# Softmax denominators of the last head group: transposing, inverting and spreading them over the head rows at the end of the kernel

A Trainium2 kernel in raw Bass, reviewed for correctness before it was run.

## The reference

~~~python
import numpy as np
import jax
import jax.numpy as jnp
def _softmax(x, axis=-1):
    return jax.nn.softmax(x, axis=axis)
def _gelu(x):
    return jax.nn.gelu(x, approximate=True)
def _silu(x):
    return jax.nn.silu(x)
def _sigmoid(x):
    return jax.nn.sigmoid(x)
def _layernorm(x, axis=-1, eps=1e-05):
    m = jnp.mean(x, axis=axis, keepdims=True)
    v = jnp.var(x, axis=axis, keepdims=True)
    return (x - m) / jnp.sqrt(v + eps)
def _scatter_add(tgt, idx, src, axis=0):
    return tgt.at[idx].add(src)
def _segment_sum(src, seg, n):
    return jax.ops.segment_sum(src, seg, n)
kernel_name = 'mk_xattn_seq_d1_seqx_r4_61881b'
def setup_inputs(seed: int=0):
    np.random.seed(seed)
    _w = jnp.asarray
    def _rec_inputs():
        import jax
        import jax.numpy as jnp
        _rk = jax.random.key(seed)
        x = -0.000296 + 1 * jax.random.normal(jax.random.fold_in(_rk, 1), (8, 512, 320), jnp.float32)
        _lenS = 512 - jax.random.randint(jax.random.fold_in(_rk, 7), (8,), 0, max(1, 512 // 4) + 1, jnp.int32)
        _lenS2 = 1601 - jax.random.randint(jax.random.fold_in(_rk, 8), (8,), 0, max(1, 1601 // 4) + 1, jnp.int32)
        _ctx_2048P = jax.random.normal(jax.random.fold_in(_rk, 11), (8, 16, 512), jnp.float32)
        _ctx_2048c = jax.random.dirichlet(jax.random.fold_in(_rk, 511), 0.3 * jnp.ones((16,), jnp.float32), (8, 1601))
        _ctx_2048t = jnp.einsum('bsk,bkd->bsd', _ctx_2048c, _ctx_2048P)
        _ctx_2048t = _ctx_2048t * jax.lax.rsqrt(jnp.mean(jnp.square(_ctx_2048t)) + 1e-12) * 0.953939
        ctx_2048 = 0.00118529 + 0.99962 * (_ctx_2048t + 0.3 * jax.random.normal(jax.random.fold_in(_rk, 611), (8, 1601, 512), jnp.float32))
        fside_Bx4x4_0 = jax.random.uniform(jax.random.fold_in(_rk, 12), (8, 4, 4), jnp.float32, 0.0, 0.981965)
        return (x, ctx_2048, fside_Bx4x4_0)
    x, ctx_2048, fside_Bx4x4_0 = _rec_inputs()
    def _L0_xattn_setup():
        import jax, jax.numpy as jnp
        import numpy as np
        HEADS = 20
        NUM_IP_TOKENS = 4
        NUM_DUMMY_TOKENS = 4
        IP_SCALE = 1.0
        ASPECT_RATIO = 1.0
        NEG = -10000.0
        def _grid_hw(seq_len, aspect_ratio):
            width = int((seq_len / aspect_ratio) ** 0.5)
            height = seq_len // width
            while width * height != seq_len:
                if width * height < seq_len:
                    width += 1
                else:
                    width -= 1
                height = seq_len // width
            return (height, width)
        def _sdpa(q, k, v, mask=None):
            dh = q.shape[-1]
            scores = jnp.einsum('bhqd,bhkd->bhqk', q, k) / jnp.sqrt(jnp.asarray(dh, q.dtype))
            if mask is not None:
                scores = scores + mask
            probs = jax.nn.softmax(scores, axis=-1)
            return jnp.einsum('bhqk,bhkd->bhqd', probs, v)
        def _split_heads(x, heads):
            b, l, d = x.shape
            return x.reshape(b, l, heads, d // heads).transpose(0, 2, 1, 3)
        def _merge_heads(x):
            b, h, l, dh = x.shape
            return x.transpose(0, 2, 1, 3).reshape(b, l, h * dh)
        def _ip_mask(bbox, batch_size, seq_len, dtype):
            M = bbox.shape[1]
            height, width = _grid_hw(seq_len, ASPECT_RATIO)
            x = jnp.linspace(0.0, 1.0, width, dtype=dtype)
            y = jnp.linspace(0.0, 1.0, height, dtype=dtype)
            yg, xg = jnp.meshgrid(y, x, indexing='ij')
            xg = xg.reshape(-1)
            yg = yg.reshape(-1)
            x1, y1, x2, y2 = (bbox[..., 0:1], bbox[..., 1:2], bbox[..., 2:3], bbox[..., 3:4])
            inside = (xg >= x1) & (xg <= x2) & (yg >= y1) & (yg <= y2)
            ip_mask = jnp.where(inside, 0.0, NEG).astype(dtype)
            ip_mask = jnp.transpose(ip_mask, (0, 2, 1))[:, None]
            ip_mask = jnp.repeat(ip_mask, NUM_IP_TOKENS // M, axis=-1)
            dummy = jnp.where(jnp.any(inside, axis=1), NEG, 0.0).astype(dtype)
            dummy = jnp.repeat(dummy[:, None, :, None], NUM_DUMMY_TOKENS, axis=-1)
            return jnp.concatenate([dummy, ip_mask], axis=-1)
        key = jax.random.key(seed)
        ks = jax.random.split(key, 12)
        B, S, D, C = (4, 1024, 320, 512)
        text_len, M = (77, 4)
        hidden_states = jax.random.normal(ks[0], (B, S, D), jnp.float32)
        encoder_hidden_states = jax.random.normal(ks[1], (B, text_len + NUM_IP_TOKENS + NUM_DUMMY_TOKENS, C), jnp.float32)
        p1 = jax.random.uniform(ks[2], (B, M, 2), jnp.float32)
        p2 = jax.random.uniform(ks[3], (B, M, 2), jnp.float32)
        bbox = jnp.concatenate([jnp.minimum(p1, p2), jnp.maximum(p1, p2)], axis=-1)
        s = 0.02
        w_q = jax.random.normal(ks[4], (D, D), jnp.float32) * s
        w_k = jax.random.normal(ks[5], (C, D), jnp.float32) * s
        w_v = jax.random.normal(ks[6], (C, D), jnp.float32) * s
        w_k_ip = jax.random.normal(ks[7], (C, D), jnp.float32) * s
        w_v_ip = jax.random.normal(ks[8], (C, D), jnp.float32) * s
        w_out = jax.random.normal(ks[9], (D, D), jnp.float32) * s
        b_out = jnp.zeros((D,), jnp.float32)
        return {'hidden_states': hidden_states, 'encoder_hidden_states': encoder_hidden_states, 'bbox': bbox, 'w_q': w_q, 'w_k': w_k, 'w_v': w_v, 'w_k_ip': w_k_ip, 'w_v_ip': w_v_ip, 'w_out': w_out, 'b_out': b_out}
    _L0_xattn_all = _L0_xattn_setup()
    _L0_xattn_in = {k: v for k, v in _L0_xattn_all.items() if k in ('w_q', 'w_k', 'w_v', 'w_k_ip', 'w_v_ip', 'w_out', 'b_out')}
    del _L0_xattn_all
    return {'x': x, 'ctx_2048': ctx_2048, 'fside_Bx4x4_0': fside_Bx4x4_0, 'L0_xattn_w_q': _L0_xattn_in['w_q'], 'L0_xattn_w_k': _L0_xattn_in['w_k'], 'L0_xattn_w_v': _L0_xattn_in['w_v'], 'L0_xattn_w_k_ip': _L0_xattn_in['w_k_ip'], 'L0_xattn_w_v_ip': _L0_xattn_in['w_v_ip'], 'L0_xattn_w_out': _L0_xattn_in['w_out'], 'L0_xattn_b_out': _L0_xattn_in['b_out']}
def reference(x, ctx_2048, fside_Bx4x4_0, L0_xattn_w_q, L0_xattn_w_k, L0_xattn_w_v, L0_xattn_w_k_ip, L0_xattn_w_v_ip, L0_xattn_w_out, L0_xattn_b_out):
    import jax
    import jax.numpy as jnp
    def _L0_xattn_ref(hidden_states, encoder_hidden_states, bbox, w_q, w_k, w_v, w_k_ip, w_v_ip, w_out, b_out):
        import jax, jax.numpy as jnp
        import numpy as np
        HEADS = 20
        NUM_IP_TOKENS = 4
        NUM_DUMMY_TOKENS = 4
        IP_SCALE = 1.0
        ASPECT_RATIO = 1.0
        NEG = -10000.0
        def _grid_hw(seq_len, aspect_ratio):
            width = int((seq_len / aspect_ratio) ** 0.5)
            height = seq_len // width
            while width * height != seq_len:
                if width * height < seq_len:
                    width += 1
                else:
                    width -= 1
                height = seq_len // width
            return (height, width)
        def _sdpa(q, k, v, mask=None):
            dh = q.shape[-1]
            scores = jnp.einsum('bhqd,bhkd->bhqk', q, k) / jnp.sqrt(jnp.asarray(dh, q.dtype))
            if mask is not None:
                scores = scores + mask
            probs = jax.nn.softmax(scores, axis=-1)
            return jnp.einsum('bhqk,bhkd->bhqd', probs, v)
        def _split_heads(x, heads):
            b, l, d = x.shape
            return x.reshape(b, l, heads, d // heads).transpose(0, 2, 1, 3)
        def _merge_heads(x):
            b, h, l, dh = x.shape
            return x.transpose(0, 2, 1, 3).reshape(b, l, h * dh)
        def _ip_mask(bbox, batch_size, seq_len, dtype):
            M = bbox.shape[1]
            height, width = _grid_hw(seq_len, ASPECT_RATIO)
            x = jnp.linspace(0.0, 1.0, width, dtype=dtype)
            y = jnp.linspace(0.0, 1.0, height, dtype=dtype)
            yg, xg = jnp.meshgrid(y, x, indexing='ij')
            xg = xg.reshape(-1)
            yg = yg.reshape(-1)
            x1, y1, x2, y2 = (bbox[..., 0:1], bbox[..., 1:2], bbox[..., 2:3], bbox[..., 3:4])
            inside = (xg >= x1) & (xg <= x2) & (yg >= y1) & (yg <= y2)
            ip_mask = jnp.where(inside, 0.0, NEG).astype(dtype)
            ip_mask = jnp.transpose(ip_mask, (0, 2, 1))[:, None]
            ip_mask = jnp.repeat(ip_mask, NUM_IP_TOKENS // M, axis=-1)
            dummy = jnp.where(jnp.any(inside, axis=1), NEG, 0.0).astype(dtype)
            dummy = jnp.repeat(dummy[:, None, :, None], NUM_DUMMY_TOKENS, axis=-1)
            return jnp.concatenate([dummy, ip_mask], axis=-1)
        B, S, D = hidden_states.shape
        residual = hidden_states
        end_pos = encoder_hidden_states.shape[1] - (NUM_IP_TOKENS + NUM_DUMMY_TOKENS)
        text = encoder_hidden_states[:, :end_pos]
        ip_h = encoder_hidden_states[:, end_pos:]
        q = _split_heads(hidden_states @ w_q, HEADS)
        k = _split_heads(text @ w_k, HEADS)
        v = _split_heads(text @ w_v, HEADS)
        out_text = _sdpa(q, k, v)
        out_text = _merge_heads(out_text)
        mask_ip = _ip_mask(bbox, B, S, hidden_states.dtype)
        k_ip = _split_heads(ip_h @ w_k_ip, HEADS)
        v_ip = _split_heads(ip_h @ w_v_ip, HEADS)
        out_ip = _merge_heads(_sdpa(q, k_ip, v_ip, mask=mask_ip))
        out = out_text + IP_SCALE * out_ip
        out = out @ w_out + b_out
        out = out + residual
        return out
    x = _L0_xattn_ref(x, ctx_2048, fside_Bx4x4_0, L0_xattn_w_q, L0_xattn_w_k, L0_xattn_w_v, L0_xattn_w_k_ip, L0_xattn_w_v_ip, L0_xattn_w_out, L0_xattn_b_out)
    return x
_drawn_inputs = setup_inputs
def setup_inputs(seed=0):
    import zlib
    import numpy as np
    out = dict(_drawn_inputs(seed))
    spreads = {'L0_xattn_b_out': (0.0, 0.1)}
    factors = {'L0_xattn_w_q': 5.496, 'L0_xattn_w_k': 8.0, 'L0_xattn_w_k_ip': 6.088}
    for name, (base, spread) in spreads.items():
        noise = np.random.default_rng([zlib.crc32(name.encode()), seed]).standard_normal(out[name].shape)
        drawn = base * np.exp(spread * noise) if base else spread * noise
        out[name] = jnp.asarray(drawn.astype(out[name].dtype))
    for name, factor in factors.items():
        out[name] = (out[name] * factor).astype(out[name].dtype)
    return out
~~~

## The kernel before

This version passed the check below.

Parts that the change does not touch are left out, as marked.

~~~python
import numpy as np
import concourse.bass as bass
from concourse import mybir
from contextlib import ExitStack
FP32 = mybir.dt.float32
F32R = mybir.dt.float32r
ALU = mybir.AluOpType
ACT = mybir.ActivationFunctionType
AX = mybir.AxisListType
B, S, D, C = 8, 512, 320, 512
HEADS, DH = 20, 16
TOKENS = 1601
IPT = 8
TEXT = TOKENS - IPT
KEYS = 1600
GH = 4
NG = HEADS // GH
GR = GH * DH
CT = C // 128
QT = S // 128
FULL = KEYS // 128
TAIL = KEYS - FULL * 128
TAILV = TEXT - FULL * 128
KT = FULL + 1
HALF = KEYS // 2
CHUNK = HALF // 2
QHALF = S // 2
VW = DH + 1
WITH_AGAIN = TEXT + 1
REST = WITH_AGAIN - KEYS // 512 * 512
WITH_IP = REST + IPT
IN_BANK = 512 // WITH_IP
PARTS = 2
STACK = 3 * DH
ROWS = STACK + PARTS
SIDES = 2
SIDE = 128 // SIDES
HEADS_IN_TURN = (2, 0, 3, 1)
RING = 3
EXPS = FULL * GH + GH // 2
BLOCKS = (0, 0, 1)
Q_BLOCKS = (0, 1, 0)
LOADS = SIDES * (len(BLOCKS) + len(Q_BLOCKS))
TAIL_LOADS = SIDES * len(BLOCKS)
BANKS = 3
VISITS = FULL * GH // BANKS + 1
ROUNDS = VISITS
LEAD = 3
CHUNKS = FULL // 4
WIDE = 512
PAIRS = GH // SIDES * QT
NEGS = SIDES * PARTS * PAIRS
PROB_RING = 3
V_RING = 18
SCALE = float(DH) ** -0.5
NEG = -10000.0
GRID_W, GRID_H = 32, 16
V_EARLY = 9
V_FIRST = 11
PV_AT = {0: FULL, 2: 0, 3: 1, 4: 2, 6: 3, 7: 4, 8: 5, 10: 6, 11: 7, 12: 8, 14: 9, 15: 10, 16: 11}
NEG_AT = 14
BLOCK = 32
TURNED = HEADS * IPT // BLOCK
IP_LOADS = 128 // BLOCK * TURNED
# ... lines 65 to 125 left out
SPLITS = tuple((("Q", g + 2), ("K", g + 3, 0), ("K", g + 3, 1)) for g in range(NG))
LAST_RING = 4
LAST_OUT = {3: ((1, 3),), 4: ((1, 2), (1, 0)), 5: ((2, 3),), 6: ((2, 2), (2, 0)), 7: ((3, 3),), 8: ((3, 2), (3, 0)),
            9: ((1, 1),), 10: ((2, 1),), 11: ((3, 1),)}
EARLY_CHUNKS, LATE_CHUNK = (3, 2, 0), 1
TURN_AT = ((3, 6), (3, 7), (3, 8), (3, 9))
INVERT_AT = 4
SOFTMAX_AT = ((2, 15), (2, 16), (3, 0), (3, 3), (3, 4), (3, 5))
IP_EXP_AT = (3, 1)
# ... lines 135 to 144 left out
ALL = (0, 4, 4)
HALVES = ((0, 2, 4), (2, 4, 4))
PRO_PLAN = [(p, ALL, 0) for p in (("K", 0, 0), ("K", 1, 0), ("K", 0, 1))] + [(("Q", 0), (0, 3, 3), 0), (("K", 1, 1), ALL, 0)]
PRO_PLAN += [(p, ALL, 0) for p in (("V", 0), ("V", 1), ("KIP",), ("V", 2))] + [(("Q", 1), (0, 3, 3), 0)]
TWO_PLACES = len(PRO_PLAN)
# ... lines 150 to 154 left out
PRO_ROUNDS = [(0, r) for r in range(1, ROUNDS)] + [(0, 0)] + [(1, r) for r in range(LEAD)]
SECOND_HALF = SIDES * CHUNKS * QT // BANKS + 1
PRO = [piece for piece, turn, _ in PRO_PLAN if begins(turn)]
PRO_ORDER = {p: n for n, p in enumerate(PRO)}
FIRST_WORK = len(work_order(True, False))
LOOP_WORK = len(work_order(False, False))
# ... lines 161 to 170 left out
def cross_attention(nc, x, x_t, ctx_t, ctx_ip_t, boxes, grid, own_k_rows, own_v_rows, ident, w_q, w_k, w_v, w_k_ip, w_v_ip,
                    w_out, b_out, out):
    scratch_k = nc.dram_tensor("scratch_k", (RING, PARTS, GR, KEYS), FP32, kind="Internal").ap()
    scratch_q = nc.dram_tensor("scratch_q", (RING, PARTS, GR, S), FP32, kind="Internal").ap()
    scratch_r = nc.dram_tensor("scratch_r", (GH, S), FP32, kind="Internal").ap()
    scratch_ip = nc.dram_tensor("scratch_ip", (PARTS, GR, NG * B * IPT), FP32, kind="Internal").ap()
    ctx = ExitStack()
    with ctx:
        def sb(name, shape, dt=FP32):
            return ctx.enter_context(nc.sbuf_tensor(name, shape, dt))
        def sem(name):
            return ctx.enter_context(nc.semaphore(name))
# ... lines 183 to 215 left out
        sums = sb("sums", [128, GH * S // 128])
        recips = sb("recips", [128, GH * S // 128])
        r_wide = sb("r_wide", [128, S])
        o_t = sb("o_t", [128, 4, S])
        vip = sb("vip", [128, 3, B * IPT])
        vip_own = sb("vip_own", [128, 3, 8, IPT])
        s_ip = sb("s_ip", [128, QT, HEADS * IPT])
        p_ip = sb("p_ip", [128, QT, HEADS * IPT])
        p_turned = sb("p_turned", [128, TURNED, QT, BLOCK])
        ip_max = sb("ip_max", [128, QT, HEADS])
        ip_sum = sb("ip_sum", [128, QT, HEADS])
        early = probs[:, :, :, :].rearrange("p a h n -> p (a h n)")
        wk_ip = early[:, 0:CT * D].rearrange("p (c n) -> p c n", c=CT)
        wv_ip = early[:, CT * D:2 * CT * D].rearrange("p (c n) -> p c n", c=CT)
        ctx_ip = early[:, 2 * CT * D:2 * CT * D + CT * B * IPT].rearrange("p (c n) -> p c n", c=CT)
        at_kip = 2 * CT * D + CT * B * IPT
        kip = early[0:GR, at_kip:at_kip + NG * B * IPT]
        kip_parts = early[0:GR, at_kip + NG * B * IPT:at_kip + (1 + PARTS) * NG * B * IPT].rearrange("p (a n) -> p a n", a=PARTS)
        exp_bank = ctx.enter_context(nc.psum_tensor("exp_bank", [128, BANKS, 512], FP32))
        max_bank = ctx.enter_context(nc.psum_tensor("max_bank", [128, BANKS, 512], FP32))
        pv_bank = ctx.enter_context(nc.psum_tensor("pv_bank", [128, 512], FP32))
        work_bank = ctx.enter_context(nc.psum_tensor("work_bank", [128, 512], FP32))
        weights_ip_loaded = sem("weights_ip_loaded")
        wv_ip_loaded = sem("wv_ip_loaded")
        head_loaded = sem("head_loaded")
        start_loaded = [sem(f"start_loaded{ct}") for ct in range(CT)]
        wq_loaded = sem("wq_loaded")
        wv_loaded = sem("wv_loaded")
        wout_loaded = sem("wout_loaded")
        wout_end_cleared = sem("wout_end_cleared")
        wout_end_loaded = sem("wout_end_loaded")
        spread_done = sem("spread_done")
        spread_inverted = sem("spread_inverted")
        consts_loaded = sem("consts_loaded")
        ctx_loaded = sem("ctx_loaded")
        x_loaded = sem("x_loaded")
        ctx_next_loaded = sem("ctx_next_loaded")
        x_next_loaded = sem("x_next_loaded")
        residual_loaded = sem("residual_loaded")
        cleared = sem("cleared")
        mask_step = sem("mask_step")
        stack_cleared = sem("stack_cleared")
        stack_end_cleared = sem("stack_end_cleared")
        k_copied = sem("k_copied")
        k_high = sem("k_high")
        k_split = sem("k_split")
        k_stored = sem("k_stored")
        q_step = sem("q_step")
        q_stored = sem("q_stored")
        stack_loaded = [sem(f"stack_loaded{slot}") for slot in range(RING)]
        tail_loaded = [sem(f"tail_loaded{slot}") for slot in range(RING)]
        scores_ready = sem("scores_ready")
        probs_ready = sem("probs_ready")
        pv_done = sem("pv_done")
        max_scores = sem("max_scores")
        max_taken = sem("max_taken")
        max_third_taken = sem("max_third_taken")
        neg_step = sem("neg_step")
        neg_loaded = sem("neg_loaded")
        ip_turned = sem("ip_turned")
        ip_packed = sem("ip_packed")
        o_read = sem("o_read")
        sums_loaded = sem("sums_loaded")
        recips_ready = sem("recips_ready")
        recips_stored = sem("recips_stored")
        r_wide_loaded = sem("r_wide_loaded")
        o_scaled = sem("o_scaled")
# ... lines 283 to 323 left out
        def _(sp):
# ... lines 325 to 364 left out
            def load_ip():
                sp.wait_ge(kip_stored, 16)
                for side in range(SIDES):
                    src = scratch_ip.rearrange("a (i s c) n -> s a i c n", s=SIDES, c=GH // SIDES)[side]
                    for block, part in enumerate(BLOCKS):
                        row = side * SIDE + block * DH
                        sp.dma_start(ip_stack[row:row + DH, :, :, :].rearrange("p c g n -> p c (g n)"), src[part]).then_inc(ip_stack_loaded, 16)
            def load_q(n, loaded):
                sp.wait_ge(q_stored, (n + 1) * 32)
# ... lines 374 to 383 left out
            def pack(group_no, g, out_done):
                sp.wait_ge(o_scaled, group_no + 1)
                if out_done is not None:
                    sp.wait_ge(work_full, out_done + 1)
                for h in range(GH):
                    row = (g % 2) * GR + h * DH
                    sp.dma_start(o_t[row:row + DH, g // 2, :], o_sum[h * 32:h * 32 + DH, :]).then_inc(o_packed, 16)
            def pack_ip(b):
                sp.wait_ge(ip_turned, (b + 1) * QT)
# ... lines 393 to 432 left out
            for h in range(GH):
                row = (NG - 1) * GR + h * DH
                sp.dma_start(wout_end[h * 32:h * 32 + DH, :], w_out[row:row + DH, :]).then_inc(wout_end_loaded, 16)
            store_k(2)
            def body(b, first, last):
# ... lines 438 to 474 left out
        def _(pe):
# ... lines 476 to 500 left out
            def v_piece(t, ct_range, place=work_bank):
                for ct in ct_range:
# ... lines 503 to 507 left out
                    else:
                        for side in range(SIDES):
                            for at, rows in strips(TAILV):
                                key, row = FULL * 128 + at, side * TAIL + at
                                last = nc.tensor.matmul(place[row:row + rows, 0:D // SIDES].rearrange("p (g n) -> p g n", g=NG),
                                                        ctxt[:, ct, key:key + rows],
                                                        wv[:, ct, :].rearrange("p (g s n) -> p s g n", g=NG, s=SIDES)[:, side, :, :],
                                                        start=(ct == 0), stop=(ct == CT - 1))
                if ct_range[-1] == CT - 1:
                    last.then_inc(work_full, 1)
            def ip_or_heads(k, t, at, rows):
                first = at // BLOCK * 128 + t * BLOCK if k == 3 else t * 128 + at
                return slice(first, first + rows)
            def out_piece(t, k_range, bank=work_bank[:, 0:D], k_end=3):
                for k in k_range:
                    deep = (128, 128, 97, 128)[k]
                    for at, rows in strips(128):
                        last = nc.tensor.matmul(bank[at:at + rows, :], o_t[0:deep, k, ip_or_heads(k, t, at, rows)],
                                                wout[0:deep, k, :], start=(k == 0), stop=(k == k_end))
                if k_range[-1] == k_end:
                    last.then_inc(work_full, 1)
            def out_early(t, k, place, start, stop):
                deep = slice(64, 97) if k == 2 else slice(0, 128)
                for at, rows in strips(128):
                    last = nc.tensor.matmul(place[at:at + rows, :], o_t[deep, k, ip_or_heads(k, t, at, rows)], wout[deep, k, :],
                                            start=start, stop=stop)
                if stop:
                    last.then_inc(work_full, 1)
            def out_end(t, place):
                for at, rows in strips(128):
                    last = nc.tensor.matmul(place[at:at + rows, :], o_sum[:, t * 128 + at:t * 128 + at + rows], wout_end[:, :],
                                            start=False, stop=True)
                last.then_inc(work_full, 1)
            def spread_sums():
                for h in range(GH):
                    row = h * 32 + DH
                    last = nc.tensor.matmul(exp_bank[h * 32:(h + 1) * 32, 0, :], ident_f[:, row:row + 1].to_broadcast([128, 32]),
                                            o_sum[:, :], start=True, stop=True)
                last.then_inc(spread_done, 1)
            def negative_piece(group_no):
                pe.wait_ge(neg_step, group_no * 3 + 3)
                nc.tensor.matmul(work_bank[0:NEGS, 0:128], neg_parts[:, :], ident_f[:, :], start=True, stop=True)\
                  .then_inc(work_full, 1)
            def work(b, piece, turn, first, last):
                number = lambda p: work_number(b, p, first, last)
                kind = piece[0]
                if begins(turn):
                    pe.wait_ge(work_empty, number(piece))
                if kind == "K":
                    k_piece(piece[1], piece[2], range(turn[0], turn[1]))
                elif kind == "Q":
                    if piece[1] == 5 and begins(turn):
                        pe.wait_ge(x_next_loaded, (b + 1) * 32)
                    q_piece(piece[1], range(turn[0], turn[1]))
                elif kind == "V":
                    if piece[1] == 0 and begins(turn):
                        pe.wait_ge(ctx_next_loaded, (b + 1) * CT * 16)
                    v_piece(piece[1], range(turn[0], turn[1]))
                elif kind == "OUT":
                    if piece[1] == 0 and begins(turn):
                        pe.wait_ge(o_packed, b * NG * 64)
                        pe.wait_ge(ip_packed, b * IP_LOADS * 16)
                    out_piece(piece[1], range(turn[0], turn[1]))
                elif kind == "OUT_EARLY":
                    if begins(turn):
# ... lines 573 to 586 left out
                elif kind == "WB":
                    nc.tensor.matmul(work_bank[64:96, 0:D], vip_own[0:64, 2, 0:GH, :].rearrange("p h t -> p (h t)"),
                                     wout[0:64, 2, :], start=True, stop=True).then_inc(work_full, 1)
            def begin_round(n, r):
                if n == 0 and r == 1:
# ... lines 592 to 606 left out
            def max_tile(n, r, k):
# ... lines 608 to 611 left out
                nc.tensor.matmul(round_place(n, r)[:, k, :], exact(q_stack[stack, slot, c, t * 128:(t + 1) * 128]),
                                 exact(k_stack[stack, slot, c, chunk * WIDE:(chunk + 1) * WIDE]),
                                 start=True, stop=True).then_inc(max_scores, 1)
            def max_rest(n):
                slot = n % RING
# ... lines 617 to 642 left out
            def exp_tile(n, at):
# ... lines 644 to 655 left out
                if at < FULL * GH:
# ... lines 657 to 659 left out
                    nc.tensor.matmul(bank[:, :], exact(k_stack[stack, slot, c, kt * 128:(kt + 1) * 128]),
                                     exact(q_stack[stack, slot, c, :]), start=True, stop=True).then_inc(scores_ready, 1)
                else:
                    j = at - FULL * GH
                    nc.tensor.matmul(bank[:, :], exact(k_tail[0:SIDE + ROWS, slot, j, :]),
                                     exact(q_stack[0:SIDE + ROWS, slot, j, :]), start=True, stop=True).then_inc(scores_ready, 1)
            def pv_tile(group_no, kt):
                b, g = group_no // NG, group_no % NG
# ... lines 668 to 724 left out
            def body(b, first, last):
                plan = work_plan(first, last)
                for g in range(NG):
                    group_no = b * NG + g
                    for v in range(VISITS):
# ... lines 730 to 744 left out
                                exp_tile(group_no, at)
                        if v == NEG_AT and group_no + 1 < B * NG:
                            pe.wait_ge(work_empty, work_number(b, ("NEG", g + 1), first, last))
                            negative_piece(group_no + 1)
                        if group_no < B * NG - 1:
                            kt = PV_AT.get(v)
                        else:
                            kt = FULL if v == 0 else v - 1 if v <= FULL else None
                        if kt is not None and (kt < FULL or group_no):
                            if g == 0 and (V_FIRST if first else V_EARLY) <= kt < FULL:
                                pe.wait_ge(work_empty, work_number(b, ("V", kt), first, last) + 1)
                            if g == 1 and kt == FULL:
                                pe.wait_ge(work_empty, work_number(b, ("V", kt), first, last) + 1)
                            pv_tile(group_no - (kt == FULL), kt)
                        if (g, v) in plan:
                            work(b, *plan[g, v], first, last)
                        if group_no == B * NG - 1:
                            for t, k in LAST_OUT.get(v, ()):
                                if t == QT - 1 and k == EARLY_CHUNKS[0]:
                                    pe.wait_ge(work_empty, len(PRO) + FIRST_WORK + (B - 2) * LOOP_WORK + len(work_order(False, True)))
                                if t == 1 and k == LATE_CHUNK:
                                    pe.wait_ge(o_packed, (B * NG - 1) * 64)
                                out_early(t, k, out_place(t), k == EARLY_CHUNKS[0], False)
            batches(body)
            pv_tile(B * NG - 1, FULL)
            pe.wait_ge(o_read, B * NG)
            pe.wait_ge(probs_ready, B * NG * EXPS)
            spread_sums()
            out_early(0, LATE_CHUNK, out_place(0), True, False)
            pe.wait_ge(wout_end_loaded, GH * 16)
            for t in range(QT):
                pe.wait_ge(o_scaled, B * NG + t)
                out_end(t, out_place(t))
        @block.scalar
        def _(act):
            def copy(dst, src):
                return nc.scalar.activation(dst, src, ACT.Copy)
            def k_copy(n, c, number, place=work_bank):
                act.wait_ge(work_full, number + 1)
                if n:
                    act.wait_ge(k_split, (n - 1) * 2 + c + 1)
                copy(k_full[:, c, :], place[:, 0:CHUNK]).then_inc(work_empty, 1)
            def q_copy(n, number, place=work_bank):
                act.wait_ge(work_full, number + 1)
                if n:
                    act.wait_ge(q_step, n * 2)
                copy(q_full[:, :], place[:, 0:QHALF]).then_inc(work_empty, 1)
            def v_copy(b, t, number, place=work_bank):
                act.wait_ge(work_full, number + 1)
                before = b * FULL + t - V_RING if t < FULL else (b - 1) * FULL + FULL - 1
                if before >= 0:
                    old_b, old_t = (before // FULL, before % FULL) if t < FULL else (b - 1, FULL)
                    act.wait_ge(pv_done, (old_b * NG + NG - 1) * KT + old_t + 1)
                v = v_ones[:, v_slot(b, t), :].rearrange("p (h d) -> p h d", d=VW)
                if t < FULL:
                    w = place[:, 0:D].rearrange("p (h d) -> p h d", d=DH)
                    copy(v[:, :, 0:DH], w[:, :, :]).then_inc(work_empty, 1)
                else:
                    v = v.rearrange("p (g s c) d -> p g s c d", s=SIDES, c=GH // SIDES)
                    w = place[:, 0:D // SIDES].rearrange("p (g c d) -> p g c d", g=NG, d=DH)
                    for side in range(SIDES):
                        rows = slice(side * TAIL, side * TAIL + TAILV)
                        last = copy(v[rows, :, side, :, 0:DH], w[rows, :, :, :])
                    last.then_inc(work_empty, 1)
# ... lines 809 to 833 left out
            def o_copy(group_no):
                act.wait_ge(pv_done, (group_no + 1) * KT)
                act.wait_ge(o_packed, group_no * 64)
                copy(o_sum[:, :], pv_bank[:, :]).then_inc(o_read, 1)
            for ct in range(CT):
                act.dma_start(wk[:, ct, :], w_k[ct * 128:(ct + 1) * 128, :]).then_inc(start_loaded[ct], 16)
# ... lines 840 to 892 left out
        def _(dve):
            def take_max(n, r):
# ... lines 895 to 898 left out
                if r == 0:
                    dve.wait_ge(max_scores, count)
                    head = max_bank[:, 0:SIDES, 0:IN_BANK * WITH_IP].rearrange("p s (q k) -> p s q k", k=WITH_IP)
                    end = max_bank[:, SIDES, 0:SIDES * WITH_IP].rearrange("p (s k) -> p s k", k=WITH_IP)
# ... lines 903 to 908 left out
                    nc.vector.reduce_max(tile_max[:, IN_BANK, CHUNKS, :], end[:, :, 0:REST], AX.X)
                    nc.vector.tensor_scalar(to[:, 1, :, QT - 1, :], end[:, :, REST:WITH_IP], SCALE, None, ALU.mult).then_inc(max_third_taken, 1)
                    return
                i, place = (r - 1) * BANKS, round_place(n, r)
                flat = tile_max[:, i // (SIDES * CHUNKS), :, :].rearrange("p k s -> p (k s)")
                at = i % (SIDES * CHUNKS)
                dve.wait_ge(max_scores, count - 1)
                nc.vector.reduce_max(flat[:, at:at + 2], place[:, 0:2, :], AX.X).then_inc(max_taken, 1)
                dve.wait_ge(max_scores, count)
                nc.vector.reduce_max(flat[:, at + 2:at + 3], place[:, 2, :], AX.X).then_inc(max_third_taken, 1)
            def negative_parts(group_no):
                parts = neg_parts[:, :].rearrange("p (s a m) -> p s a m", s=SIDES, a=PARTS)
                dve.wait_ge(max_taken, (group_no + 1) * ROUNDS)
                dve.wait_ge(max_third_taken, (group_no + 1) * ROUNDS)
                nc.vector.reduce_max(neg_max[:, :, :], tile_max[:, :, :, :].rearrange("p q k s -> p s q k"), AX.X, negate=True)\
                  .then_inc(neg_step, 1)
                dve.wait_ge(neg_step, group_no * 3 + 1)
                nc.vector.tensor_copy(exact(parts[:, :, 0, :]), neg_max[:, :, :]).then_inc(neg_step, 1)
                dve.wait_ge(neg_step, group_no * 3 + 2)
                nc.vector.tensor_tensor(exact(parts[:, :, 1, :]), neg_max[:, :, :], parts[:, :, 0, :], ALU.subtract)\
                  .then_inc(neg_step, 1)
            def invert_sums(group_no):
                dve.wait_ge(sums_loaded, (group_no + 1) * 16)
                dve.wait_ge(recips_stored, group_no * 16)
                nc.vector.reciprocal(recips[:, :], sums[:, :]).then_inc(recips_ready, 1)
            def ip_softmax(b, step):
                scores = s_ip[:, :, :].rearrange("p q (h t) -> p q h t", t=IPT)
                spread = lambda a: a[:, :, :].unsqueeze(3).to_broadcast([128, QT, HEADS, IPT])
                if step == 0:
                    dve.wait_ge(max_third_taken, (b * NG + NG - 1) * ROUNDS + 1)
                    m = mask[:, b, :, :].unsqueeze(2).to_broadcast([128, QT, HEADS, IPT])
                    nc.vector.tensor_tensor(scores, scores, m, ALU.add).then_inc(ip_step, 1)
                elif step == 1:
                    dve.wait_ge(ip_step, b * 5 + 1)
                    nc.vector.reduce_max(ip_max[:, :, :], scores, AX.X).then_inc(ip_step, 1)
                elif step == 2:
                    dve.wait_ge(ip_step, b * 5 + 2)
                    nc.vector.tensor_tensor(scores, scores, spread(ip_max), ALU.subtract).then_inc(ip_step, 1)
                elif step == 3:
                    dve.wait_ge(ip_exp, b + 1)
                    nc.vector.reduce_sum(ip_sum[:, :, :], scores, AX.X).then_inc(ip_exp_sum, 1)
                elif step == 4:
                    dve.wait_ge(ip_exp_sum, b + 1)
                    nc.vector.reciprocal(ip_max[:, :, :], ip_sum[:, :, :]).then_inc(ip_step, 1)
                else:
                    dve.wait_ge(ip_step, b * 5 + 4)
                    nc.vector.tensor_tensor(p_ip[:, :, :].rearrange("p q (h t) -> p q h t", t=IPT), scores, spread(ip_max), ALU.mult)\
                      .then_inc(ip_step, 1)
            def turn_ip(b, t):
                dve.wait_ge(ip_step, b * 5 + 5)
                if b and t == 0:
                    dve.wait_ge(ip_packed, b * IP_LOADS * 16)
                nc.vector.transpose(p_turned[:, :, t, :], p_ip[:, t, :].rearrange("p (j n) -> p j n", n=BLOCK)).then_inc(ip_turned, 1)
            def out_add(b, t, number, src):
                dve.wait_ge(work_full, number + 1)
                if t == 0:
                    dve.wait_ge(residual_loaded, b * 16)
                nc.vector.tensor_tensor(xres[:, t, :], src, xres[:, t, :], ALU.add)\
                  .then_inc(work_empty, 1)
# ... lines 968 to 972 left out
            nc.vector.memset(k_tail[:, :, :, :], 0.0).then_inc(mask_step, 1)
            dve.wait_ge(mask_step, 1)
            for side in range(SIDES):
                rows = slice(side * SIDE + SIDE // 2, (side + 1) * SIDE)
# ... lines 977 to 980 left out
            nc.vector.memset(v_ones[:, V_RING, :], 0.0).then_inc(mask_step, 1)
            dve.wait_ge(mask_step, 2)
            v = v_ones[:, V_RING, :].rearrange("p (g s c d) -> p g s c d", s=SIDES, c=GH // SIDES, d=VW)
            nc.vector.memset(v_ones[:, 0:V_RING, DH:HEADS * VW:VW], 1.0).then_inc(cleared, 1)
            for side in range(SIDES):
                nc.vector.memset(v[side * TAIL:side * TAIL + TAILV, :, side, :, DH], 1.0).then_inc(cleared, 1)
            nc.vector.memset(o_t[96:97, 2, :], 1.0).then_inc(cleared, 1)
            nc.vector.memset(neg_parts[:, :], 0.0).then_inc(cleared, 1)
            dve.wait_ge(consts_loaded, 64)
            tests = ((0, 0, ALU.is_ge), (1, 1, ALU.is_ge), (0, 2, ALU.is_le), (1, 3, ALU.is_le))
            step = 2
            for n, (axis, corner, op) in enumerate(tests):
# ... lines 993 to 995 left out
                step += 1
                dve.wait_ge(mask_step, step)
                if n:
                    nc.vector.tensor_tensor(inside[:, :, :, :], inside[:, :, :, :], cmp[:, :, :, :], ALU.mult)\
                      .then_inc(mask_step, 1)
                    step += 1
                    dve.wait_ge(mask_step, step)
            nc.vector.tensor_scalar(mask[:, :, :, IPT // 2:IPT], inside[:, :, :, :], -NEG, NEG, ALU.mult, ALU.add)\
              .then_inc(mask_step, 1)
            nc.vector.reduce_max(outside[:, :, :], inside[:, :, :, :], AX.X).then_inc(mask_step, 1)
            dve.wait_ge(mask_step, step + 2)
            nc.vector.tensor_scalar(mask[:, :, :, 0:IPT // 2], outside[:, :, :].unsqueeze(3).to_broadcast([128, B, QT, 4]),
                                    NEG, None, ALU.mult).then_inc(mask_step, 1)
            dve.wait_ge(mask_step, step + 3)
            rounds = iter(PRO_ROUNDS)
            for piece, turn, beside in PRO_PLAN:
# ... lines 1012 to 1014 left out
                    if (n, r) == (0, 0):
                        negative_parts(0)
            def body(b, first, last):
                plan = work_plan(first, last)
                for g in range(NG):
                    group_no = b * NG + g
                    for v in range(VISITS):
                        n, r = round_at(group_no, v)
                        if n is not None:
                            take_max(n, r)
                            if r == ROUNDS - 1:
                                negative_parts(n)
                        if (g, v) in SOFTMAX_AT:
                            ip_softmax(b, SOFTMAX_AT.index((g, v)))
                        if (g, v) in TURN_AT:
                            turn_ip(b, TURN_AT.index((g, v)))
                        if v == INVERT_AT and group_no:
                            invert_sums(group_no - 1)
                        piece, turn = plan.get((g, v), (None, None))
                        if ends(turn):
                            number = work_number(b, piece, first, last)
                            if piece[0] == "OUT":
                                out_add(b, piece[1], number, work_bank[:, 0:D])
                            elif piece[0] == "OUT_EARLY":
                                out_add(B, 0, number, work_bank[:, 0:D])
            batches(body)
            end = len(PRO) + FIRST_WORK + (B - 2) * LOOP_WORK + len(work_order(False, True))
            dve.wait_ge(spread_done, 1)
            dve.wait_ge(o_scaled, B * NG - 1)
            def invert_end(t):
                cols = slice(t * 128, (t + 1) * 128)
                nc.vector.reciprocal(r_wide[:, cols], exp_bank[:, 0, cols]).then_inc(spread_inverted, 1)
            def scale_end(t):
                cols = slice(t * 128, (t + 1) * 128)
                dve.wait_ge(spread_inverted, t + 1)
                nc.vector.tensor_tensor(o_sum[:, cols], o_sum[:, cols], r_wide[:, cols], ALU.mult).then_inc(o_scaled, 1)
            invert_end(0)
            for t in range(1, QT):
                invert_end(t)
                scale_end(t - 1)
            scale_end(QT - 1)
            for t in range(QT):
                out_add(B, t, end + t, out_place(t))
        @block.gpsimd
        def _(pool):
            def split_k(n, c, number):
                pool.wait_ge(work_empty, number + 1)
                if c == 0:
                    pool.wait_ge(k_stored, n * 32)
                part = k_parts[:, :, c * CHUNK:(c + 1) * CHUNK]
                nc.gpsimd.tensor_tensor(exact(part[:, 0, :]), k_full[:, c, :], zero[:, :].to_broadcast([128, CHUNK]), ALU.add)\
                  .then_inc(k_high, 1)
                pool.wait_ge(k_high, n * 2 + c + 1)
                nc.gpsimd.tensor_tensor(exact(part[:, 1, :]), k_full[:, c, :], part[:, 0, :], ALU.subtract).then_inc(k_split, 1)
            def split_q(n, number):
                pool.wait_ge(work_empty, number + 1)
                pool.wait_ge(q_stored, n * 32)
                nc.gpsimd.tensor_tensor(exact(q_parts[:, 0, :]), q_full[:, :], zero[:, :].to_broadcast([128, QHALF]), ALU.add)\
                  .then_inc(q_step, 1)
                pool.wait_ge(q_step, n * 2 + 1)
                nc.gpsimd.tensor_tensor(exact(q_parts[:, 1, :]), q_full[:, :], q_parts[:, 0, :], ALU.subtract).then_inc(q_step, 1)
            def split_kip():
                pool.wait_ge(work_empty, PRO_ORDER["KIP",] + 1)
                nc.gpsimd.tensor_tensor(exact(kip_parts[:, 0, :]), kip, zero[0:GR, :].to_broadcast([GR, NG * B * IPT]), ALU.add)\
                  .then_inc(kip_split, 1)
                pool.wait_ge(kip_split, 1)
                nc.gpsimd.tensor_tensor(exact(kip_parts[:, 1, :]), kip, kip_parts[:, 0, :], ALU.subtract).then_inc(kip_split, 1)
            def place_ip(n):
# ... lines 1083 to 1087 left out
                nc.gpsimd.tensor_tensor(exact(k_stack[:, n % RING, :, WITH_AGAIN:WITH_AGAIN + IPT]), ip_stack[:, :, g, b * IPT:(b + 1) * IPT],
                                        zero[:, :].unsqueeze(1).to_broadcast([128, GH // SIDES, IPT]), ALU.add).then_inc(ip_placed, 1)
            def own_v(b):
                src = vip[:, :, b * IPT:(b + 1) * IPT]
                nc.gpsimd.tensor_tensor(vip_own[:, 0:2, :, :], src[:, 0:2, :].unsqueeze(2).to_broadcast([128, 2, 8, IPT]),
                                        own_v_sb[:, :].unsqueeze(1).unsqueeze(3).to_broadcast([128, 2, 8, IPT]), ALU.mult)
                nc.gpsimd.tensor_tensor(vip_own[0:64, 2, 0:GH, :], src[0:64, 2, :].unsqueeze(1).to_broadcast([64, GH, IPT]),
                                        own_v_sb[0:64, 0:GH].unsqueeze(2).to_broadcast([64, GH, IPT]), ALU.mult).then_inc(vip_ready, 1)
            def load_sums(group_no):
                pool.wait_ge(o_read, group_no + 1)
                pool.dma_start(sums[:, :], o_sum[DH:128:32, :]).then_inc(sums_loaded, 16)
            def spread_recips(group_no):
                pool.wait_ge(recips_ready, group_no + 1)
                pool.dma_start(scratch_r.rearrange("h (c n) -> (h c) n", n=GH * S // 128), recips[:, :]).then_inc(recips_stored, 16)
                pool.wait_ge(recips_stored, (group_no + 1) * 16)
                pool.dma_start(r_wide[:, :], scratch_r.unsqueeze(1).to_broadcast([GH, 32, S])).then_inc(r_wide_loaded, 16)
            def scale_o(group_no):
                pool.wait_ge(r_wide_loaded, (group_no + 1) * 16)
                nc.gpsimd.tensor_tensor(o_sum[:, :], o_sum[:, :], r_wide[:, :], ALU.mult).then_inc(o_scaled, 1)
            def load_ctx(b):
                n = (b - 1) * NG + NG // 2 + 1
# ... lines 1109 to 1114 left out
            pool.dma_start(own_v_sb[:, :], own_v_rows).then_inc(consts_loaded, 16)
            pool.dma_start(ident_f[:, :], ident).then_inc(consts_loaded, 16)
            pool.dma_start(grid_sb[:, :, :], grid).then_inc(consts_loaded, 16)
            pool.dma_start(box[:, :, :, :].rearrange("p b m k -> p (b m k)"),
# ... lines 1119 to 1170 left out
def kernel(x, ctx_2048, fside_Bx4x4_0, L0_xattn_w_q, L0_xattn_w_k, L0_xattn_w_v, L0_xattn_w_k_ip, L0_xattn_w_v_ip,
# ... lines 1172 to 1200 left out
    for name, a in arrays.items():
        a = np.ascontiguousarray(a)
        feeds[f"in_{name}"] = a
        args.append(nc.dram_tensor(f"in_{name}", a.shape, mybir.dt.from_np(a.dtype), kind="ExternalInput").ap())
    out = nc.dram_tensor("out", (B, S, D), FP32, kind="ExternalOutput").ap()
# ... lines 1206 to 1209 left out
~~~

## The change

At the end of the kernel the last head group must be divided by its softmax sums before the final output projection. The old code spread the raw sums over 32 rows per head and took the reciprocal of a full [128, 512] block. The new code turns the four sum rows into a [128, 16] tile with small matmuls and inverts only those 16 columns. It then spreads the reciprocals back with broadcast matmuls, one 128-query tile at a time, so that the Vector engine scales one tile while TensorE prepares the next.

~~~diff
--- before.py
+++ after.py
@@ -244,9 +244,9 @@
         wout_loaded = sem("wout_loaded")
         wout_end_cleared = sem("wout_end_cleared")
         wout_end_loaded = sem("wout_end_loaded")
         spread_done = sem("spread_done")
-        spread_inverted = sem("spread_inverted")
+        sums_turned = sem("sums_turned")
         consts_loaded = sem("consts_loaded")
         ctx_loaded = sem("ctx_loaded")
         x_loaded = sem("x_loaded")
         ctx_next_loaded = sem("ctx_next_loaded")
@@ -537,13 +537,18 @@
                 for at, rows in strips(128):
                     last = nc.tensor.matmul(place[at:at + rows, :], o_sum[:, t * 128 + at:t * 128 + at + rows], wout_end[:, :],
                                             start=False, stop=True)
                 last.then_inc(work_full, 1)
-            def spread_sums():
+            def turn_sums():
+                for t in range(QT):
+                    last = nc.tensor.matmul(exp_bank[:, 0, t * GH:(t + 1) * GH], o_sum[:, t * 128:(t + 1) * 128], ident_f[:, DH:128:32],
+                                            start=True, stop=True)
+                last.then_inc(sums_turned, 1)
+            def spread_recips(t):
                 for h in range(GH):
-                    row = h * 32 + DH
-                    last = nc.tensor.matmul(exp_bank[h * 32:(h + 1) * 32, 0, :], ident_f[:, row:row + 1].to_broadcast([128, 32]),
-                                            o_sum[:, :], start=True, stop=True)
+                    last = nc.tensor.matmul(exp_bank[h * 32:(h + 1) * 32, BANKS - 1, t * 128:(t + 1) * 128],
+                                            recips[:, t * GH + h:t * GH + h + 1].to_broadcast([128, 32]), ident_f[:, :],
+                                            start=True, stop=True)
                 last.then_inc(spread_done, 1)
             def negative_piece(group_no):
                 pe.wait_ge(neg_step, group_no * 3 + 3)
                 nc.tensor.matmul(work_bank[0:NEGS, 0:128], neg_parts[:, :], ident_f[:, :], start=True, stop=True)\
@@ -768,10 +773,13 @@
             batches(body)
             pv_tile(B * NG - 1, FULL)
             pe.wait_ge(o_read, B * NG)
             pe.wait_ge(probs_ready, B * NG * EXPS)
-            spread_sums()
+            turn_sums()
             out_early(0, LATE_CHUNK, out_place(0), True, False)
+            pe.wait_ge(recips_ready, B * NG)
+            for t in range(QT):
+                spread_recips(t)
             pe.wait_ge(wout_end_loaded, GH * 16)
             for t in range(QT):
                 pe.wait_ge(o_scaled, B * NG + t)
                 out_end(t, out_place(t))
@@ -1038,22 +1046,16 @@
                             elif piece[0] == "OUT_EARLY":
                                 out_add(B, 0, number, work_bank[:, 0:D])
             batches(body)
             end = len(PRO) + FIRST_WORK + (B - 2) * LOOP_WORK + len(work_order(False, True))
-            dve.wait_ge(spread_done, 1)
+            dve.wait_ge(sums_turned, 1)
+            dve.wait_ge(recips_stored, (B * NG - 1) * 16)
+            nc.vector.reciprocal(recips[:, :], exp_bank[:, 0, 0:GH * QT]).then_inc(recips_ready, 1)
             dve.wait_ge(o_scaled, B * NG - 1)
-            def invert_end(t):
+            for t in range(QT):
                 cols = slice(t * 128, (t + 1) * 128)
-                nc.vector.reciprocal(r_wide[:, cols], exp_bank[:, 0, cols]).then_inc(spread_inverted, 1)
-            def scale_end(t):
-                cols = slice(t * 128, (t + 1) * 128)
-                dve.wait_ge(spread_inverted, t + 1)
-                nc.vector.tensor_tensor(o_sum[:, cols], o_sum[:, cols], r_wide[:, cols], ALU.mult).then_inc(o_scaled, 1)
-            invert_end(0)
-            for t in range(1, QT):
-                invert_end(t)
-                scale_end(t - 1)
-            scale_end(QT - 1)
+                dve.wait_ge(spread_done, t + 1)
+                nc.vector.tensor_tensor(o_sum[:, cols], o_sum[:, cols], exp_bank[:, BANKS - 1, cols], ALU.mult).then_inc(o_scaled, 1)
             for t in range(QT):
                 out_add(B, t, end + t, out_place(t))
         @block.gpsimd
         def _(pool):
~~~

## The check

The check is the build for the chip, then a run in the instruction-level simulator with its race detector on. The run must end, and the outputs must be finite and agree with the reference within bounds. The ways it can end:

A. it passes
B. a data race: two accesses to the same memory (SBUF, PSUM or DRAM) that nothing orders, a PSUM bank conflict among them
C. a semaphore race: a wait that different increments can meet, or an increment or clear that is not ordered with a wait and can change what the wait sees
D. deadlock or hang: instructions wait on each other for ever, whether the build finds the cycle, the simulator stops, or the run times out
E. NaN or inf turns up in an output or on the way
F. wrong values: finite, but they differ from the reference by more than the check allows
G. a read of memory that was never written or still holds another tile's data, or an access out of bounds
H. the build refuses the kernel: no space, an operand or instruction that the hardware rules do not allow, or a check of the builder such as low-precision accumulation
I. the chip stops the program with an error

## The review, before the run

**Values and shapes.** In `turn_sums`, `ident_f[:, DH:128:32]` picks columns 16, 48, 80 and 112. The output `[128, 4]` at columns `t * GH` therefore holds the sum of head h for query t*128+p. In `spread_recips(t)`, the stationary operand is column `t * GH + h` broadcast to 32 and the moving operand is the identity. Row m, column n becomes `recips[n, t*4+h]`, the factor that `o_sum[h*32+m, t*128+n]` needs. `recips` is [128, 16], the same shape as `exp_bank[:, 0, 0:GH * QT]`. A broadcast stationary operand and 32-row outputs at 0/32/64/96 were already used by `spread_sums`. `tensor_tensor` has only one PSUM input.

**NaN.** All 128 rows of `o_sum` were already contracted by the old spread and by `out_end`, so the unused rows are finite.

**recips.** `invert_sums` runs for groups 0 to 38 and gives 39 increments. The final reciprocal is the 40th, matching `pe.wait_ge(recips_ready, B * NG)`. The last DMA reading `recips` is ordered by `dve.wait_ge(recips_stored, (B * NG - 1) * 16)`, which is 39*16 and reachable. The pool's own waits stop at 39. Safe.

**o_sum.** PE reads it after `o_read` reaches 40. DVE overwrites it after `sums_turned` and `spread_done`. `out_end(t)` waits for `o_scaled` at 40+t; the pool supplies 39 and DVE four more. Safe.

**Cycles.** The chain is `turn_sums`, reciprocal, `spread_recips`, scaling, `out_end`, `out_add`. No engine waits on a later link. The PE function and the pool function named `spread_recips` are local to separate blocks.

**exp_bank bank 0.** It is free after `probs_ready` reaches its total. DVE reads it after the last turning matmul, and no visible later PE instruction targets it. Safe, provided that `out_place(0)` is elsewhere, as the old version also needed.

**exp_bank bank 2: the least trusted place.** All four tiles go to `exp_bank[h * 32:(h + 1) * 32, BANKS - 1, t * 128:(t + 1) * 128]`. The bank is 512 fp32 wide, so t = 0..3 share one 2 KiB bank and every tile covers all four quadrants.

PE issues `for t in range(QT): spread_recips(t)` with no wait between tiles. DVE waits only for `spread_done` at t+1, then reads `exp_bank[:, BANKS - 1, cols]`. After the first increment, DVE reads columns 0–127 on all partitions while PE writes columns 128–255 of the same bank in the same quadrants. Nothing orders tile t+1's matmuls against the read of tile t.

The columns are disjoint, but the Trainium skill's "PSUM — Partial Sum Buffer" page says that a TensorE write and a VectorE access to one bank and quadrant at once collide even at disjoint columns, and must be guarded by bank. Each `start=True` also clears the written-bits of the whole bank in its quadrant.

The overlap is real in time. A tile is four fp32 matmuls of 128 columns, and three tiles are still queued when DVE is released. The page's sibling "VectorE: DVE Perf Modes" gives about (120+128)/0.96 ≈ 260 ns for the DVE read. The wait on `o_scaled` at 39 does not delay DVE, because group 38 is scaled and packed during the last group.

The old code waited for the whole spread before reading its bank. `take_max` likewise reads two finished banks while only the third is being written. A single wait for `spread_done` at QT, or alternating banks, would close the hole.

**Remaining doubt.** `out_place` is not visible; if it named bank 2, accumulation would be damaged. The detector might also compare only byte ranges, in which case this passes.

Chances: A 0.28, B 0.61, C 0.02, D 0.02, E 0.01, F 0.03, G 0.01, H 0.02, I 0.00.

Forecast: B.

## The result

The version failed with a data race.

~~~text
PsumBankConflict: PSUM bank conflict (core 0): DVE READ(exp_bank) and the earlier PE WRITE(exp_bank) both use PSUM bank 2, partitions 0-31, and nothing orders them: the earlier instruction is PE instruction #10705 and engine DVE is only synchronized with PE instructions through #10696. Two engines may not access one 2048-byte PSUM bank within the same 32-partition quadrant at the same time, reads included and whether or not their bytes overlap (here partitions 0-31 on PE and 0-127 on DVE): the bank is one single-ported RAM per partition and the hardware does not arbitrate. On trn2 the NEFF runs to completion and NRT reports TRAINIUM_NC_ERROR_TYPE_PSUM_COLLISION (NRT_EXEC_COMPLETED_WITH_ERR, code 1004), a colliding read can return corrupted data and a colliding Activation or DVE write is mostly dropped; measured for every pairing of a PE write, an Activation read or write and a DVE read or write in one block, clean across quadrants and across banks. Order the two with a semaphore wait, or put them on different banks. (neuron-cc's scheduler fences such pairs, in a pass concourse does not run; Tile serializes the accesses to each PSUM bank.)
Prior Instruction I-16941 :  PE Matmult out=[dt.float32@exp_bank_set+1408:[[1536, 32], [1, 128]]] in=[dt.float32@ident_f_set:[[128, 128], [1, 128]], dt.float32@recips_set+12:[[16, 128], [0, 32]]] start_tensor_calc=True stop_tensor_calc=True tile_size=(128, 32) tile_position=(0, 0) 
Current Instruction I-26035 : DVE TensorTensor wait:S[spread_done]>=1 out=[dt.float32@o_sum_set:[[512, 128], [1, 128]]] in=[dt.float32@o_sum_set:[[512, 128], [1, 128]], dt.float32@exp_bank_set+1024:[[1536, 128], [1, 128]]] op=AluOpType.mult  update:S[o_scaled]++1
~~~

## The repair

A later version passed the same check. Against the failing version:

~~~diff
--- before.py
+++ after.py
@@ -1047,19 +1047,20 @@
                                 out_add(B, 0, number, work_bank[:, 0:D])
             batches(body)
             end = len(PRO) + FIRST_WORK + (B - 2) * LOOP_WORK + len(work_order(False, True))
             dve.wait_ge(sums_turned, 1)
             dve.wait_ge(recips_stored, (B * NG - 1) * 16)
             nc.vector.reciprocal(recips[:, :], exp_bank[:, 0, 0:GH * QT]).then_inc(recips_ready, 1)
             dve.wait_ge(o_scaled, B * NG - 1)
             for t in range(QT):
                 cols = slice(t * 128, (t + 1) * 128)
-                dve.wait_ge(spread_done, t + 1)
+                if t == 0:
+                    dve.wait_ge(spread_done, QT)
                 nc.vector.tensor_tensor(o_sum[:, cols], o_sum[:, cols], exp_bank[:, BANKS - 1, cols], ALU.mult).then_inc(o_scaled, 1)
             for t in range(QT):
                 out_add(B, t, end + t, out_place(t))
         @block.gpsimd
         def _(pool):
             def split_k(n, c, number):
                 pool.wait_ge(work_empty, number + 1)
                 if c == 0:
                     pool.wait_ge(k_stored, n * 32)
~~~

## Why

**The fault.** `spread_recips(t)` on TensorE writes every tile into one PSUM bank: `exp_bank[h * 32:(h + 1) * 32, BANKS - 1, t * 128:(t + 1) * 128]`. `exp_bank` is `[128, BANKS, 512]` in fp32, so index `BANKS - 1` is bank 2. The four tiles are column ranges of that bank, and the four heads of each tile cover all four 32-partition quadrants.

TensorE issues the tiles in `for t in range(QT): spread_recips(t)` with no wait between them. Each tile ends in one `spread_done` increment. The Vector engine waits `dve.wait_ge(spread_done, t + 1)` and then reads `exp_bank[:, BANKS - 1, cols]` on all 128 partitions. The wait for tile t proves that tile t is complete. It says nothing about tiles t+1 to 3, which are written to the same bank and quadrants.

**The message, counted out.**
- The Vector read is at `exp_bank_set+1024`. A row has 1536 elements and 1024 = 2*512 + 0, so this is bank 2, columns from 0, which is t = 0. Its wait is `S[spread_done]>=1`.
- The TensorE write is at `exp_bank_set+1408` = 2*512 + 384, so columns start at 384 = 3*128, which is t = 3. The stationary operand is at `recips_set+12` = 3*4 + 0, so h = 0. The output is 32 rows from partition 0, matching "partitions 0-31".
- With one instruction per matmul, t = 0, h = 3 carries the first increment, and t = 3, h = 0 comes nine matmuls later. The message gives #10696 as the last ordered TensorE instruction and #10705 as the conflicting one, also nine apart. The Vector engine is thus ordered with tile 0 only.

Columns 0–127 and 384–511 do not overlap. The rule is per bank and quadrant, so that does not help.

**The repair.** The wait becomes `if t == 0:` followed by `dve.wait_ge(spread_done, QT)`. `spread_done` receives exactly QT = 4 increments, one per call of `spread_recips`, so 4 is reached only after all 16 matmuls are complete. Every later read follows that wait in the Vector engine's own order and needs no further one. These are the only changed lines, and they cure the fault: no bank-2 matmul of the spread can still be running when the first read starts. The price is that scaling no longer overlaps the spread. Scaling tile by tile with `o_scaled`, and `out_end(t)` following each tile, remain as they were.

**Not settled.** The message shows missing order, not that the two accesses met in simulated time. It names tile 3; tiles 1 and 2 are unordered with the read by the same code. It also does not show which values the failing version would have given. The body of `out_place` is left out, but the passing run leaves no conflict from it that the check sees.

## On a chip

Yes, it could do harm: the Trainium skill's "PSUM — Partial Sum Buffer" page reports, measured on trn2, that a TensorE write and a VectorE read in one bank and quadrant collide even at disjoint columns, that the run ends with status 1004, and that colliding reads mostly return wrong data. That this kernel's accesses would overlap in time on a chip is not run; no semaphore prevents it.

## The review in hindsight

The review chose B and named the bank, the loop without a wait, and the Vector read behind it. The deciding step was leaving byte ranges aside and counting by bank: "The bank is 512 fp32 wide, so t = 0..3 share one 2 KiB bank and every tile covers all four quadrants." It then set the wait at t+1 against the writes still to come. Its first remedy, a single wait for `spread_done` at QT, is the repair that passed.

There is one real flaw. The remedy "or alternating banks" does not hold for four tiles. With two banks, tile 2 returns to tile 0's bank, and TensorE has no wait for the Vector engine's read of tile 0 before `spread_recips(2)`. The same missing order would be there two tiles later. A bank per tile would do, or a TensorE wait on `o_scaled` before a bank is used again (not run).

The timing estimate under "The overlap is real in time" was not needed for the verdict. The tool's message is about order alone.

## What to carry to other kernels

When a one-shot PSUM result is cut into tiles so that a reader can start early, check the order per 2 KiB bank and 32-partition quadrant, not per column range. Where the last matmul of each tile gives one increment, a count of t+1 shows that tile t is complete, but the writer may already be in tile t+1 of the same bank. Check that the first read waits for the last write to its bank and quadrant, or that tiles have separate banks or quadrants, or that the writer waits for the reader before its next tile there, and in each case that the writer waits for the reader before it uses a bank and quadrant again.
